# Attention-phase prefetch of the first round's node rows into a single T buffer, and its load semaphore

A Trainium2 kernel in raw Bass, reviewed for correctness before it was run.

## The reference

~~~python
import numpy as np
import jax
import jax.numpy as jnp
def _softmax(x, axis=-1):
    return jax.nn.softmax(x, axis=axis)
def _gelu(x):
    return jax.nn.gelu(x, approximate=True)
def _silu(x):
    return jax.nn.silu(x)
def _sigmoid(x):
    return jax.nn.sigmoid(x)
def _layernorm(x, axis=-1, eps=1e-05):
    m = jnp.mean(x, axis=axis, keepdims=True)
    v = jnp.var(x, axis=axis, keepdims=True)
    return (x - m) / jnp.sqrt(v + eps)
def _scatter_add(tgt, idx, src, axis=0):
    return tgt.at[idx].add(src)
def _segment_sum(src, seg, n):
    return jax.ops.segment_sum(src, seg, n)
kernel_name = 'mk_gps_d1_gnn_r8_ff7e29'
def setup_inputs(seed: int=0):
    np.random.seed(seed)
    _w = jnp.asarray
    def _rec_inputs():
        import jax
        import jax.numpy as jnp
        _gk = jax.random.key(seed)
        x = -0.0002117 + 1 * jax.random.normal(jax.random.fold_in(_gk, 1), (12500, 256), jnp.float32)
        src = jax.random.randint(jax.random.fold_in(_gk, 2), (200000,), 0, 12500, jnp.int32)
        dst = jax.random.randint(jax.random.fold_in(_gk, 3), (200000,), 0, 12500, jnp.int32)
        _o = jnp.argsort(dst, stable=True)
        src = src[_o]
        dst = dst[_o]
        edge_weight = jax.random.uniform(jax.random.fold_in(_gk, 12), (200000,), jnp.float32, 0.0, 1)
        return (x, src, dst, edge_weight)
    x, src, dst, edge_weight = _rec_inputs()
    def _L0_gnn_setup():
        import jax, jax.numpy as jnp
        import numpy as np
        N_NODES = 12500
        key = jax.random.key(seed)
        k1, k2, k3, k4 = jax.random.split(key, 4)
        inp = jax.random.normal(k1, (12500, 256), dtype=jnp.float32)
        edge_index = jax.random.randint(k2, (2, 400000), 0, N_NODES, dtype=jnp.int64)
        edge_weight = jax.random.uniform(k3, (400000,), dtype=jnp.float32)
        fan_in, fan_out = (256, 256)
        limit = float(np.sqrt(6.0 / (fan_in + fan_out)))
        weight = jax.random.uniform(k4, (256, 256), dtype=jnp.float32, minval=-limit, maxval=limit)
        return {'input': inp, 'edge_index': edge_index, 'edge_weight': edge_weight, 'weight': weight}
    _L0_gnn_all = _L0_gnn_setup()
    _L0_gnn_in = {k: v for k, v in _L0_gnn_all.items() if k in ('weight',)}
    del _L0_gnn_all
    def _L0_mix_setup():
        import jax, jax.numpy as jnp
        import numpy as np
        import math
        EMBED = 256
        HEADS = 4
        HEAD_DIM = EMBED // HEADS
        OUT_DIM = 256
        LN_EPS = 1e-05
        def _qkv_init(key):
            spread = math.sqrt(3.0 / EMBED)
            gain, delta = (0.01, 0.01)
            w = jax.random.uniform(key, (EMBED, EMBED), minval=-spread, maxval=spread) * gain
            return w + delta * jnp.eye(EMBED, dtype=w.dtype)
        def _layer_norm(x, g, b):
            mu = jnp.mean(x, axis=-1, keepdims=True)
            var = jnp.mean(jnp.square(x - mu), axis=-1, keepdims=True)
            return (x - mu) * jax.lax.rsqrt(var + LN_EPS) * g + b
        def _split_heads(x, B, S):
            return x.reshape(B, S, HEADS, HEAD_DIM).transpose(0, 2, 1, 3)
        key = jax.random.key(seed)
        ks = jax.random.split(key, 6)
        seq = jax.random.normal(ks[0], (4, 1024, EMBED), dtype=jnp.float32)
        wq = _qkv_init(ks[1])
        wk = _qkv_init(ks[2])
        wv = _qkv_init(ks[3])
        bound = 1.0 / math.sqrt(EMBED)
        wo = jax.random.uniform(ks[4], (OUT_DIM, EMBED), minval=-bound, maxval=bound)
        bo = jax.random.uniform(ks[5], (OUT_DIM,), minval=-bound, maxval=bound)
        ln_k_g = jnp.ones((HEAD_DIM,), jnp.float32)
        ln_k_b = jnp.zeros((HEAD_DIM,), jnp.float32)
        ln_v_g = jnp.ones((HEAD_DIM,), jnp.float32)
        ln_v_b = jnp.zeros((HEAD_DIM,), jnp.float32)
        return {'seq': seq, 'wq': wq, 'wk': wk, 'wv': wv, 'wo': wo, 'bo': bo, 'ln_k_g': ln_k_g, 'ln_k_b': ln_k_b, 'ln_v_g': ln_v_g, 'ln_v_b': ln_v_b}
    _L0_mix_all = _L0_mix_setup()
    _L0_mix_in = {k: v for k, v in _L0_mix_all.items() if k in ('wq', 'wk', 'wv', 'wo', 'bo', 'ln_k_g', 'ln_k_b', 'ln_v_g', 'ln_v_b')}
    del _L0_mix_all
    def _L0_ffn_setup():
        import jax, jax.numpy as jnp
        import numpy as np
        C = 256
        EPS = 1e-05
        N_ITERS = 30
        def _layernorm(x, w, bias):
            mu = jnp.mean(x, axis=-1, keepdims=True)
            var = jnp.mean(jnp.square(x - mu), axis=-1, keepdims=True)
            return (x - mu) * jax.lax.rsqrt(var + EPS) * w + bias
        key = jax.random.key(seed)
        kx, kw, kb, klw, klb = jax.random.split(key, 5)
        x = jax.random.normal(kx, (8, 256, C), dtype=jnp.float32)
        bound = 1.0 / np.sqrt(C)
        W = jax.random.uniform(kw, (C, C), minval=-bound, maxval=bound, dtype=jnp.float32)
        b = jax.random.uniform(kb, (C,), minval=-bound, maxval=bound, dtype=jnp.float32)
        ln_w = jnp.ones((C,), dtype=jnp.float32)
        ln_b = jnp.zeros((C,), dtype=jnp.float32)
        return {'x': x, 'ln_w': ln_w, 'ln_b': ln_b, 'W': W, 'b': b}
    _L0_ffn_all = _L0_ffn_setup()
    _L0_ffn_in = {k: v for k, v in _L0_ffn_all.items() if k in ('ln_w', 'ln_b', 'W', 'b')}
    del _L0_ffn_all
    return {'x': x, 'src': src, 'dst': dst, 'edge_weight': edge_weight, 'L0_gnn_weight': _L0_gnn_in['weight'], 'L0_mix_wq': _L0_mix_in['wq'], 'L0_mix_wk': _L0_mix_in['wk'], 'L0_mix_wv': _L0_mix_in['wv'], 'L0_mix_wo': _L0_mix_in['wo'], 'L0_mix_bo': _L0_mix_in['bo'], 'L0_mix_ln_k_g': _L0_mix_in['ln_k_g'], 'L0_mix_ln_k_b': _L0_mix_in['ln_k_b'], 'L0_mix_ln_v_g': _L0_mix_in['ln_v_g'], 'L0_mix_ln_v_b': _L0_mix_in['ln_v_b'], 'L0_ffn_ln_w': _L0_ffn_in['ln_w'], 'L0_ffn_ln_b': _L0_ffn_in['ln_b'], 'L0_ffn_W': _L0_ffn_in['W'], 'L0_ffn_b': _L0_ffn_in['b']}
def reference(x, src, dst, edge_weight, L0_gnn_weight, L0_mix_wq, L0_mix_wk, L0_mix_wv, L0_mix_wo, L0_mix_bo, L0_mix_ln_k_g, L0_mix_ln_k_b, L0_mix_ln_v_g, L0_mix_ln_v_b, L0_ffn_ln_w, L0_ffn_ln_b, L0_ffn_W, L0_ffn_b):
    import jax
    import jax.numpy as jnp
    def _L0_gnn_ref(input, edge_index, edge_weight, weight):
        import jax, jax.numpy as jnp
        import numpy as np
        N_NODES = 12500
        support = input @ weight
        src, dst = (edge_index[0], edge_index[1])
        msgs = support[src] * edge_weight[:, None]
        agg = jax.ops.segment_sum(msgs, dst, num_segments=N_NODES)
        return jax.nn.relu(agg)
    def _L0_mix_ref(seq, wq, wk, wv, wo, bo, ln_k_g, ln_k_b, ln_v_g, ln_v_b):
        import jax, jax.numpy as jnp
        import numpy as np
        import math
        EMBED = 256
        HEADS = 4
        HEAD_DIM = EMBED // HEADS
        OUT_DIM = 256
        LN_EPS = 1e-05
        def _qkv_init(key):
            spread = math.sqrt(3.0 / EMBED)
            gain, delta = (0.01, 0.01)
            w = jax.random.uniform(key, (EMBED, EMBED), minval=-spread, maxval=spread) * gain
            return w + delta * jnp.eye(EMBED, dtype=w.dtype)
        def _layer_norm(x, g, b):
            mu = jnp.mean(x, axis=-1, keepdims=True)
            var = jnp.mean(jnp.square(x - mu), axis=-1, keepdims=True)
            return (x - mu) * jax.lax.rsqrt(var + LN_EPS) * g + b
        def _split_heads(x, B, S):
            return x.reshape(B, S, HEADS, HEAD_DIM).transpose(0, 2, 1, 3)
        B, S, _ = seq.shape
        q = _split_heads(seq @ wq.T, B, S)
        k = _split_heads(seq @ wk.T, B, S)
        v = _split_heads(seq @ wv.T, B, S)
        k = _layer_norm(k, ln_k_g, ln_k_b)
        v = _layer_norm(v, ln_v_g, ln_v_b)
        kv = jnp.einsum('bhsd,bhse->bhde', k, v) / S
        ga = jnp.einsum('bhsd,bhde->bhse', q, kv)
        ga = ga.transpose(0, 2, 1, 3).reshape(B, S, EMBED)
        return ga @ wo.T + bo
    def _L0_ffn_ref(x, ln_w, ln_b, W, b):
        import jax, jax.numpy as jnp
        import numpy as np
        C = 256
        EPS = 1e-05
        N_ITERS = 30
        def _layernorm(x, w, bias):
            mu = jnp.mean(x, axis=-1, keepdims=True)
            var = jnp.mean(jnp.square(x - mu), axis=-1, keepdims=True)
            return (x - mu) * jax.lax.rsqrt(var + EPS) * w + bias
        def step(h, _):
            h = h + 0.01 * jnp.tanh(h)
            h = h * jax.nn.sigmoid(h)
            h = _layernorm(h, ln_w, ln_b)
            h = jnp.einsum('bsc,dc->bsd', h, W) + b
            return (h, None)
        x, _ = jax.lax.scan(step, x, None, length=N_ITERS)
        return x
    edge_index = jnp.stack([src, dst])
    xn = _layernorm(x, axis=-1)
    x = x + _L0_gnn_ref(xn, edge_index, edge_weight, L0_gnn_weight) + _L0_mix_ref(xn[None], L0_mix_wq, L0_mix_wk, L0_mix_wv, L0_mix_wo, L0_mix_bo, L0_mix_ln_k_g, L0_mix_ln_k_b, L0_mix_ln_v_g, L0_mix_ln_v_b)[0]
    x = x + _L0_ffn_ref(_layernorm(x, axis=-1)[None], L0_ffn_ln_w, L0_ffn_ln_b, L0_ffn_W, L0_ffn_b)[0]
    return x
_drawn_inputs = setup_inputs
def setup_inputs(seed=0):
    import zlib
    import numpy as np
    out = dict(_drawn_inputs(seed))
    spreads = {'L0_mix_ln_k_g': (1.0, 0.6),
     'L0_mix_ln_k_b': (0.0, 0.8),
     'L0_mix_ln_v_g': (1.0, 0.6),
     'L0_mix_ln_v_b': (0.0, 0.8),
     'L0_ffn_ln_w': (1.0, 0.2),
     'L0_ffn_ln_b': (0.0, 0.1)}
    factors = {'L0_mix_wq': 8.0, 'L0_mix_wk': 8.0, 'L0_mix_wv': 8.0, 'L0_mix_wo': 8.0, 'L0_mix_bo': 4.023}
    for name, (base, spread) in spreads.items():
        noise = np.random.default_rng([zlib.crc32(name.encode()), seed]).standard_normal(out[name].shape)
        drawn = base * np.exp(spread * noise) if base else spread * noise
        out[name] = jnp.asarray(drawn.astype(out[name].dtype))
    for name, factor in factors.items():
        out[name] = (out[name] * factor).astype(out[name].dtype)
    return out
~~~

## The kernel before

This version passed the check below.

Parts that the change does not touch are left out, as marked.

~~~python
from contextlib import ExitStack
import concourse.bass as bass
from concourse import mybir
F32 = mybir.dt.float32
F32R = mybir.dt.float32r
I32 = mybir.dt.int32
ALU = mybir.AluOpType
ACT = mybir.ActivationFunctionType
AX_X = mybir.AxisListType.X
N, D, E = 12500, 256, 200000
HEADS, HD = 4, 64
STEPS = 30
EPS = 1e-5
R = 125
TILES = N // R
KC = 17
CAP = KC * 128
QUADS = 5
QT = 4
ROUND = QT * QUADS
ROUNDS = TILES // ROUND
SLOTS = 3 * QUADS
TRIPS = STEPS // 3
EARLY_G = 22
EARLY_X = ROUND
G_TRIPS = (TILES - EARLY_G) // 2
LAST_G = G_TRIPS // TRIPS
assert EARLY_G + 2 * G_TRIPS == TILES and LAST_G == ROUNDS - 2 and G_TRIPS == LAST_G * TRIPS + TRIPS - 1
A_ROWS = N // 128
A_DEEP = 4
A_GROUPS = A_ROWS // A_DEEP
A_RING = 4
A_LOOPS = A_GROUPS // A_RING
A_HALF = A_LOOPS // 2
A_REST = N - A_ROWS * 128
assert A_GROUPS * A_DEEP + 1 == A_ROWS and A_LOOPS * A_RING == A_GROUPS and 0 < A_REST <= 128
KV_STEPS = 10
K_RING = 5
LAST_B = TILES // KV_STEPS - 1
UC = 125
BLOCKS, BLOCK = 125, 1600
# ... lines 42 to 57 left out
G_A = grouped((2, 3, 2, 2, 2, 2, 2, 2))
G_B = grouped((2, 3, 2, 3, 2, 3, 2))
A_FIRST, B_FIRST = 0, len(G_A)
HOT_LAG, MUL_LAG = 1, 2
A_TAIL, B_TAIL = 10, 2
# ... lines 63 to 66 left out
B_G = [Plan(KV_STEPS, 0, spread(KC, 4), 1, 1, (4, 5, 6, 6)), Plan(KV_STEPS, 4, spread(KC, 4), 1, 1, (8, 9, 9, 9))]
SPLIT = (0, 1, 2, 4, 5, 6, 8, 9, 10, 12, 13)
X_AT = (0, 6)
BY_ACT = (0, 1, 2)
BY_POOL = (3,)
def build(nc, x, src, dst, ew, w_gnn, wq, wk_t, wv_t, wo_t, bo, gk, bk, gv, bv, ln_w, ln_b, wf_t, bf, out):
    xn_d = nc.dram_tensor("xn_d", [N, D], F32).ap()
    x1_d = nc.dram_tensor("x1_d", [N, D], F32).ap()
    gen_d = nc.dram_tensor("gen_d", [N + R, D], F32).ap()
    def rows(t, tile, n=1):
        return t[bass.ds(tile * R, n * R), :].rearrange("(t p) f -> p t f", p=R)
    def deep(t, first, n):
        return t[0:A_ROWS * 128, :].rearrange("(p t) f -> p t f", t=A_ROWS)[:, bass.ds(first, n), :]
    ctx = ExitStack()
    with ctx:
        def sb(name, shape, dt=F32):
            return ctx.enter_context(nc.sbuf_tensor(name, shape, dt))
        made = {}
        def S(name):
            if name not in made:
                made[name] = ctx.enter_context(nc.semaphore(name))
            return made[name]
        ident = sb("ident", [128, 128])
        ones = sb("ones", [128, 128])
        iota_i = sb("iota_i", [128, R], I32)
# ... lines 92 to 168 left out
        x_mv = sb("x_mv", [128, 2])
        x_ve = sb("x_ve", [128, 1])
        x_rs = sb("x_rs", [128, 1])
        first = ExitStack()
        def sb_first(name, shape, dt=F32):
            return first.enter_context(nc.sbuf_tensor(name, shape, dt))
        d_blk = sb_first("d_blk", [128, BLOCK], I32)
        d_nxt = sb_first("d_nxt", [128, BLOCK], I32)
        d_cmp = sb_first("d_cmp", [128, BLOCK])
        d_row = (d_blk, d_nxt)
        a_x = [sb_first(f"a_x{b}", [128, A_DEEP, D]) for b in range(A_RING)]
        a_n = [sb_first(f"a_n{b}", [128, A_DEEP, D]) for b in range(A_RING)]
        a_st = [sb_first(f"a_st{b}", [128, A_DEEP, 3]) for b in range(A_RING)]
        a_ve = [sb_first(f"a_ve{b}", [128, A_DEEP]) for b in range(A_RING)]
        a_sh = [sb_first(f"a_sh{b}", [128, A_DEEP]) for b in range(A_RING)]
        a_rs = [sb_first(f"a_rs{b}", [128, A_DEEP]) for b in range(A_RING)]
        z_x = sb_first("z_x", [128, 2, D])
        z_n = sb_first("z_n", [128, 2, D])
        z_st = sb_first("z_st", [128, 2, 3])
        z_ve = sb_first("z_ve", [128, 2])
        z_sh = sb_first("z_sh", [128, 2])
        z_rs = sb_first("z_rs", [128, 2])
        first.close()
        T = [sb(f"T{q}", [128, QT, D]) for q in range(QUADS)]
        h_next = sb("h_next", [128, ROUND, D])
        x_cur = sb("x_cur", [128, ROUND, D])
        st = [sb(f"st{q}", [128, QT, 3]) for q in range(QUADS)]
        ve = [sb(f"ve{q}", [128, QT]) for q in range(QUADS)]
        rs = [sb(f"rs{q}", [128, QT]) for q in range(QUADS)]
        sh = [sb(f"sh{q}", [128, QT]) for q in range(QUADS)]
        plain = ExitStack()
        v_full = [plain.enter_context(nc.sbuf_tensor(f"v_full{b}", [128, 2, 4 * R], F32)) for b in range(2)]
        plain.close()
        v_high = [sb(f"v_high{b}", [128, 2, 4 * R], F32R) for b in range(2)]
        v_low = [sb(f"v_low{b}", [128, 2, 4 * R], F32R) for b in range(2)]
        TR = ctx.enter_context(nc.psum_tensor("TR", [128, 2, 512], F32))
        MM = [ctx.enter_context(nc.psum_tensor(f"MM{b}", [128, 2, 512], F32)) for b in range(2)]
        AGG = ctx.enter_context(nc.psum_tensor("AGG", [128, 512], F32))
        XB = ctx.enter_context(nc.psum_tensor("XB", [128, 512], F32))
        K_TR = [TR[:, 0, :], TR[:, 1, :]]
        K_MM = [MM[0][:, 0, :], MM[1][:, 0, :]]
        K_ACC = [MM[0][:, 1, :], MM[1][:, 1, :]]
        def lane(t, q):
            return t[0:R, q * QT:(q + 1) * QT, :]
        def product(b):
            return MM[b][0:R].rearrange("p k (t f) -> p (k t) f", f=D)
        dst_blocks = dst.rearrange("(b k) -> b k", k=BLOCK)
# ... lines 216 to 237 left out
        def _(sp):
# ... lines 239 to 245 left out
            def a_store(i, b):
                sp.wait_ge(S("a_normed"), i * A_RING + (b + 1))
                sp.dma_start(deep(xn_d, i * (A_RING * A_DEEP) + b * A_DEEP, A_DEEP), a_n[b][:]).then_inc(S(f"a_stored{b}"), 16)
            with sp.Fori(0, A_LOOPS - 1) as i:
                for b in range(A_RING):
# ... lines 251 to 254 left out
            sp.wait_ge(S("a_normed"), A_GROUPS + 1)
            sp.dma_start(deep(xn_d, A_ROWS - 1, 1), z_n[:, 0:1, :]).then_inc(S("z_stored"), 16)
            sp.dma_start(xn_d[A_ROWS * 128:N, :], z_n[0:A_REST, 1, :]).then_inc(S("z_stored"), 16)
            sp.wait_ge(S("offsets_ready"), 1)
            n_u = sp.value_load(off_row[0:1, TILES:TILES + 1], min_val=1, max_val=E // UC)
            with sp.Fori(0, n_u) as i:
                sp.wait_ge(S("u_added"), i * 16)
                sp.dma_start(u_src[0:UC], src[bass.ds(i * UC, UC)].unsqueeze(1)).then_inc(S("u_loaded"), 16)
                sp.dma_start(u_dst[0:UC], dst[bass.ds(i * UC, UC)].unsqueeze(1)).then_inc(S("u_loaded"), 16)
                sp.dma_start(u_w[0:UC], ew[bass.ds(i * UC, UC)].unsqueeze(1)).then_inc(S("u_loaded"), 16)
                sp.dma_start(u_row[0:UC], dst[bass.ds(i * UC, UC)].partition_broadcast(UC)).then_inc(S("u_loaded"), 16)
            def g_load(j, e, before):
                if before is not None:
# ... lines 268 to 270 left out
                    sp.wait_ge(S("edge_scalars_ready"), before * 2)
                off = sp.value_load(off_row[0:1, bass.ds(j, 1)], min_val=0, max_val=E - CAP)
                for t, a in ((src_cur, src), (dst_cur, dst), (w_cur, ew)):
                    sp.dma_start(t[e][:], a[bass.ds(off, CAP)].rearrange("(p k) -> p k", k=KC)).then_inc(S(f"edges_loaded{e}"), 16)
            def g_uncovered(j):
                sp.wait_ge(S("messages_copied"), j)
                carry(sp)
                row = sp.value_load(gen_row[0:1, bass.ds(j, 1)], min_val=0, max_val=N - R)
                sp.dma_start(g_u[0:R], gen_d[bass.ds(row, R), :]).then_inc(S("g_uncovered_loaded"), 16)
            def g_inputs(j):
                sp.wait_ge(S("g_done"), j)
                sp.dma_start(g_x[0:R], x[bass.ds(j * R, R), :]).then_inc(S("g_inputs_loaded"), 16)
            def x_load(i, use):
                if use is not None:
                    sp.wait_ge(S("xb_transposed"), use + 1)
                    carry(sp)
                sp.dma_start(x_n[0:R], xn_d[bass.ds(i * R + EARLY_X * R, R), :]).then_inc(S("x_rows_loaded"), 16)
            def x_store(i):
                sp.wait_ge(S("x_summed"), i + 1)
                sp.dma_start(x1_d[bass.ds(i * R + EARLY_X * R, R), :], x_1[0:R]).then_inc(S("x_sum_stored"), 16)
            def out_store(r, q):
                sp.wait_ge(S("out_ready"), r * QUADS + (q + 1))
                carry(sp)
                sp.dma_start(rows(out, r * ROUND + QT * q, QT), lane(x_cur, q)).then_inc(S(f"out_stored{q}"), 16)
            def load_x(r, q):
                sp.wait_ge(S(f"out_stored{q}"), r * 16 + 16)
                carry(sp)
                sp.wait_ge(S("x_sum_stored"), r * (ROUND * 16) + ROUND * 16)
                carry(sp)
                sp.dma_start(lane(x_cur, q), rows(x1_d, r * ROUND + (ROUND + QT * q), QT)).then_inc(S(f"x_cur_loaded{q}"), 16)
            for b in range(A_RING):
                sp.wait_ge(S(f"a_stored{b}"), 16 * A_LOOPS)
            sp.wait_ge(S("z_stored"), 32)
            sp.wait_ge(S("u_added"), n_u * 16)
            def k_load(t, b):
                sp.dma_start(k_x[b][0:R], xn_d[bass.ds(t * R, R), :]).then_inc(S(f"k_loaded{b}"), 16)
            for b in range(K_RING):
                k_load(b, b)
            def b_trip(i, last):
                for s in range(KV_STEPS):
                    t = i * KV_STEPS + s
                    if s == B_G[0].first + 5:
                        g_load(i * 2 + 2, 0, i * 2 + 1)
                    if s == B_G[1].first + 5:
                        g_load(i * 2 + 3, 1, i * 2 + 2)
                    if s == 0:
                        g_uncovered(i * 2)
                        g_inputs(i * 2)
                    if not (last and s + K_RING >= KV_STEPS):
                        sp.wait_ge(S("k_transposed"), t + 1)
                        k_load(t + K_RING, s % K_RING)
                    if s == B_G[0].read + 1:
                        g_uncovered(i * 2 + 1)
                        g_inputs(i * 2 + 1)
            for g in range(2):
                g_load(g, g, None)
            with sp.Fori(0, LAST_B) as i:
                b_trip(i, False)
            b_trip(LAST_B, True)
            for q in range(QUADS):
                sp.dma_start(T[q][0:R], rows(xn_d, QT * q, QT)).then_inc(S(f"early_rows_loaded{q}"), 16)
            g_uncovered(EARLY_G - 2)
            g_inputs(EARLY_G - 2)
            x_load(0, None)
            g_load(EARLY_G, 0, EARLY_G - 1)
            g_uncovered(EARLY_G - 1)
            g_inputs(EARLY_G - 1)
            def f_trip(t, h, r, u, end, g, xx, last):
                if g:
                    g_load(t * 2 + (EARLY_G + 1), 1, t * 2 + EARLY_G)
                    g_uncovered(t * 2 + EARLY_G)
                if xx:
                    x_load(t * 2 + 1, xb_use(t, 0))
                    x_store(t * 2)
                if g:
                    g_inputs(t * 2 + EARLY_G)
                if xx:
                    if not (end and not g):
                        x_load(t * 2 + 2, xb_use(t, 2))
                    x_store(t * 2 + 1)
                if g:
                    g_load(t * 2 + (EARLY_G + 2), 0, t * 2 + (EARLY_G + 1))
                    g_uncovered(t * 2 + (EARLY_G + 1))
                    g_inputs(t * 2 + (EARLY_G + 1))
# ... lines 355 to 365 left out
        def _(pool):
            pool.memset(d_nxt[:], 1 << 20).then_inc(S("dst_next_filled"), 1)
            pool.memset(ident[:], 0.0).then_inc(S("pool_own"), 1)
            pool.memset(below[:], 0.0).then_inc(S("pool_own"), 1)
            pool.iota(iota_i[:], pattern=[[1, R]], base=0, channel_multiplier=0).then_inc(S("iotas_made"), 1)
# ... lines 371 to 373 left out
            pool.wait_ge(S("pool_own"), 2)
            pool.affine_select(out=ident[:], in_=ident[:], compare_op=ALU.not_equal, fill=1.0, base=0,
                               pattern=[[-1, 128]], channel_multiplier=1).then_inc(S("masks_made"), 1)
            pool.affine_select(out=below[:], in_=below[:], compare_op=ALU.is_ge, fill=1.0, base=0,
                               pattern=[[1, R]], channel_multiplier=-1).then_inc(S("masks_made"), 1)
            pool.wait_ge(S("blocks_found"), 1)
            for k in range(2):
                pool.indirect_dma_start(d_row[k][0:TILES, :], None, dst_blocks,
                                        bass.IndirectOffsetOnAxis(ap=blk_i[0:TILES, k:k + 1], axis=0)).then_inc(S("blocks_gathered"), 16)
            def rstd(out_, var, n, after, value, done, p=R):
                pool.wait_ge(S(after), value)
# ... lines 385 to 397 left out
            with pool.Fori(0, n_u) as i:
                pool.wait_ge(S("u_loaded"), i * 64 + 64)
                carry(pool)
                pool.indirect_dma_start(u_g[0:UC, :], None, xn_d,
                                        bass.IndirectOffsetOnAxis(ap=u_src[0:UC, 0:1], axis=0)).then_inc(S("u_gathered"), 16)
                pool.wait_ge(S("u_rows_ready"), i + 1)
                carry(pool)
                pool.indirect_dma_start(gen_d, bass.IndirectOffsetOnAxis(ap=u_idx[0:UC, 0:1], axis=0), u_r[0:UC, :], None,
                                        compute_op=ALU.add).then_inc(S("u_added"), 16)
                pool.wait_ge(S("u_added"), i * 16 + 16)
            def gather(j, c, e, loads):
# ... lines 409 to 411 left out
                carry(pool)
                pool.indirect_dma_start(gat[c][:], None, xn_d, bass.IndirectOffsetOnAxis(ap=src_cur[e][:, c:c + 1], axis=0)).then_inc(S(f"gathered{c}"), 16)
            def b_trip(i, last):
                for s in range(KV_STEPS):
# ... lines 416 to 423 left out
            for q in range(QUADS):
                for c in spread(KC, QUADS)[q]:
                    gather(EARLY_G - 1, c, 1, 48 * (EARLY_G // 2))
                rstd(rs[q][0:R], ve[q][0:R], QT, "early_variance", q + 1, "early_rstd")
            def x_sum(i, e):
                pool.wait_ge(S("x_sum_stored"), i * 16)
                pool.wait_ge(S("x_normed"), i)
                pool.wait_ge(S("g_done"), i + EARLY_X + 1)
                pool.wait_ge(S("attention_copied"), i + 1)
                pool.tensor_tensor(x_1[0:R], x_r[0:R], g_out[e][0:R], ALU.add).then_inc(S("x_summed"), 1)
            def g_add_uncovered(j):
                pool.wait_ge(S("g_uncovered_loaded"), j * 16 + 16)
                pool.wait_ge(S("sums_copied"), j - (EARLY_G - 2))
                pool.tensor_tensor(g_agg[0:R], g_c[0:R], g_u[0:R], ALU.add).then_inc(S("messages_copied"), 1)
            def g_add_x(j, e):
                pool.wait_ge(S("g_inputs_loaded"), j * 16 + 16)
                pool.wait_ge(S("relu_done"), j - (EARLY_G - 2))
                pool.wait_ge(S("x_summed"), j - EARLY_X - 1)
                pool.tensor_tensor(g_out[e][0:R], g_r[0:R], g_x[0:R], ALU.add).then_inc(S("g_done"), 1)
            def x_rstd(i):
                rstd(x_rs[0:R], x_ve[0:R], 1, "x_variance", i + 1, "x_rstd")
            def f_rstd(n, q):
                rstd(rs[q][0:R], ve[q][0:R], QT, "variance", n + 1, "rstd")
            def f_norm(n, q):
                pool.wait_ge(S("shifts"), n + 1)
                carry(pool)
                for t in BY_POOL:
                    last = pool.tensor_scalar(T[q][0:R, t, :], T[q][0:R, t, :], rs[q][0:R, t:t + 1], sh[q][0:R, t:t + 1], ALU.mult, ALU.add)
                last.then_inc(S("normed_by_pool"), 1)
            f_rstd(0, 0)
            f_norm(0, 0)
            f_rstd(1, 1)
            f_norm(1, 1)
            f_rstd(2, 2)
            def f_trip(t, h, r, u, end, g, xx, last):
                for s in range(SLOTS):
                    n = t * SLOTS + s
                    if not (last and s + 2 >= SLOTS):
                        f_norm(n + 2, (s + 2) % QUADS)
                    if g:
                        first_tile, second_tile = chunks_at(s, 0)
                        for c in first_tile:
                            gather(t * 2 + EARLY_G, c, 0, t * 48 + 48 * (EARLY_G // 2 + 1))
                        for c in second_tile:
                            gather(t * 2 + (EARLY_G + 1), c, 1, t * 48 + 48 * (EARLY_G // 2 + 1))
                    if xx and s == B_TAIL:
                        g_add_uncovered(t * 2 + (EARLY_G - 1))
                    if g and s == A_TAIL:
                        g_add_uncovered(t * 2 + EARLY_G)
                    if xx and s == B_TAIL + 3:
                        g_add_x(t * 2 + (EARLY_G - 1), 1)
# ... lines 475 to 485 left out
        def _(act):
# ... lines 487 to 496 left out
            def a_norm(i, b):
                act.wait_ge(S("a_shifts"), i * A_RING + (b + 1))
                act.wait_ge(S(f"a_stored{b}"), i * 16)
                for t in range(A_DEEP):
                    last = nc.scalar.activation(a_n[b][:, t, :], a_x[b][:, t, :], ACT.Identity, bias=a_sh[b][:, t:t + 1], scale=a_rs[b][:, t:t + 1])
                last.then_inc(S("a_normed"), 1)
            with act.Fori(0, A_HALF) as i:
# ... lines 504 to 516 left out
            with act.Fori(0, n_zero) as i:
                act.dma_start(rows(gen_d, i * 2, 2), zeros[0:R]).then_inc(S("zeroed"), 16)
            with act.Fori(A_HALF, A_LOOPS) as i:
                for b in range(A_RING):
                    a_norm(i, b)
            act.wait_ge(S("a_shifts"), A_GROUPS + 1)
            for t in range(2):
                last = nc.scalar.activation(z_n[:, t, :], z_x[:, t, :], ACT.Identity, bias=z_sh[:, t:t + 1], scale=z_rs[:, t:t + 1])
            last.then_inc(S("a_normed"), 1)
            def xb_copy(v, raised):
                act.wait_ge(S("xb_transposed"), v + 1)
                nc.scalar.activation(xb_t[:].rearrange("p b r -> p (b r)"), XB[:, 0:2 * R], ACT.Copy, bias=1.0 if raised else 0.0).then_inc(S("xb_copied"), 1)
            def x_copy(i, use):
                act.wait_ge(S("x_summed"), i)
# ... lines 531 to 543 left out
            def k_square(t, b):
# ... lines 545 to 547 left out
                act.wait_ge(S("k_squares_summed"), t + 1)
                nc.scalar.activation(k_sd[b][0:R], k_ss[0:R], ACT.Sqrt, bias=eps_col[0:R, 0:1], scale=1.0 / HD).then_inc(S("k_deviation"), 1)
            k_copy(0, 0)
            k_copy(1, 1)
# ... lines 552 to 564 left out
            with act.Fori(0, LAST_B) as i:
                b_trip(i, False)
            b_trip(LAST_B, True)
            def early_norm(q):
                act.wait_ge(S("early_shifts"), q + 1)
                for t in range(QT):
                    last = nc.scalar.activation(h_next[0:R, q * QT + t, :], x_cur[0:R, q * QT + t, :], ACT.Identity,
                                                bias=sh[q][0:R, t:t + 1], scale=rs[q][0:R, t:t + 1])
                last.then_inc(S("early_normed"), 1)
            def early_copy(q):
                act.wait_ge(S("early_transposed"), q + 1)
                if q >= 2:
                    act.wait_ge(S("early_multiplied"), q - 1)
                nc.scalar.activation(v_full[q % 2][:], TR[:, :, 0:4 * R], ACT.Copy, bias=1.0).then_inc(S("early_copied"), 1)
            early_copy(0)
            xb_copy(EARLY_G - 2, False)
            early_copy(1)
            for q in range(QUADS):
                if q + 2 < QUADS:
                    early_copy(q + 2)
                early_norm(q)
            def tanh(n, q, b):
                act.wait_ge(S("multiplied"), n + 1 - QUADS)
                nc.scalar.activation(T[q][0:R], product(b), ACT.Tanh).then_inc(S("tanh_done"), 1)
            def tanh_first(q, ready, value, transposed):
                act.wait_ge(S(ready), value)
                act.wait_ge(S(*transposed[:1]), transposed[1])
                nc.scalar.activation(T[q][0:R], lane(h_next, q), ACT.Tanh).then_inc(S("tanh_done"), 1)
            def silu(n, q):
                act.wait_ge(S("u_done"), n + 1)
                nc.scalar.activation(T[q][0:R], T[q][0:R], ACT.Silu).then_inc(S("silu_done"), 1)
            def norm(n, q):
                act.wait_ge(S("shifts"), n + 1)
                for t in BY_ACT:
                    last = nc.scalar.activation(T[q][0:R, t, :], T[q][0:R, t, :], ACT.Identity, bias=sh[q][0:R, t:t + 1], scale=rs[q][0:R, t:t + 1])
                last.then_inc(S("normed"), 1)
            def copy_t(n, b, split, multiplied):
                if multiplied is not None:
                    act.wait_ge(S("multiplied"), multiplied)
                act.wait_ge(S("transposed"), n + 1)
                nc.scalar.activation((v_high if split else v_full)[b][:], TR[:, :, 0:4 * R], ACT.Copy, bias=1.0).then_inc(S("transposed_copied"), 1)
            def tanh_early(q):
                tanh_first(q, "early_normed", q + 1, ("early_transposed", q + 1))
            tanh_early(0)
            tanh_early(1)
            silu(0, 0)
            tanh_early(2)
            silu(1, 1)
            norm(0, 0)
            tanh_early(3)
            silu(2, 2)
            copy_t(0, 0, 0 in SPLIT, None)
            norm(1, 1)
            tanh_early(4)
            def f_trip(t, h, r, u, end, g, xx, last):
                for s in range(SLOTS):
                    n = t * SLOTS + s
                    if xx and s == B_TAIL:
# ... lines 623 to 649 left out
                    if end and s + QUADS >= SLOTS:
                        q = s % QUADS
                        tanh_first(q, "x_normed", r * ROUND + QT * (q + 1), ("transposed", n + 1))
                    else:
                        tanh(n + QUADS, s % QUADS, (h + s) % 2)
            trips_of_f(act, f_trip)
        @block.vector
        def _(dve):
# ... lines 658 to 678 left out
            link(v.tensor_copy(p_t[0:BLOCKS, 12:13], d_blk[0:BLOCKS, 0:1]))
            v.tensor_scalar(heads[0:BLOCKS, 0:BLOCKS], ident[0:BLOCKS, 0:BLOCKS], p_t[0:BLOCKS, 12:13], None, ALU.mult).then_inc(S("heads_ready"), 1)
            link(v.tensor_tensor(d_cmp[0:BLOCKS, :], d_nxt[0:BLOCKS, :], d_blk[0:BLOCKS, :], ALU.is_lt))
            link(v.tensor_reduce(p_t[0:BLOCKS, 9:10], d_cmp[0:BLOCKS, :], AX_X, ALU.add))
# ... lines 683 to 720 left out
            link(v.tensor_scalar(p_t[0:TILES, 10:11], p_t[0:TILES, 6:7], float(E - CAP), None, ALU.min))
            v.tensor_scalar(heads[0:TILES, 0:TILES], ident[0:TILES, 0:TILES], p_t[0:TILES, 10:11], None, ALU.mult).then_inc(S("windows_ready"), 1)
            dve.wait_ge(S("windows_spread"), 1)
            v.tensor_copy(off_row[0:1, 0:TILES], XB[0:1, 128:128 + TILES]).then_inc(S("windows_copied"), 1)
# ... lines 725 to 779 left out
            def g_scalars(j, e, loads):
                dve.wait_ge(S(f"edges_loaded{e}"), loads)
                dve.wait_ge(S("hot_ready"), j * KC)
                v.tensor_scalar(d_loc[:], dst_cur[e][:], base_f[:, bass.ds(j, 1)], None, ALU.subtract).then_inc(S("edge_scalars_ready"), 1)
                v.tensor_scalar(w_loc[:], w_cur[e][:], ok_col[:, 0:1], None, ALU.mult).then_inc(S("edge_scalars_ready"), 1)
            def g_hot(j, c):
# ... lines 786 to 814 left out
            def b_trip(i, last):
                for s in range(KV_STEPS):
# ... lines 817 to 827 left out
                    for g in range(2):
                        if B_G[g].copy == s:
                            g_copy(i * 2 + g)
                        if B_G[g].read == s:
                            g_read(i * 2 + g, i * 2 + g, x_cur[0:R, bass.ds(i * 2 + g, 1), :].rearrange("p t f -> p (t f)"))
            with dve.Fori(0, LAST_B) as i:
                b_trip(i, False)
# ... lines 835 to 875 left out
            def x_var(i):
                dve.wait_ge(S("x_mean"), i + 1)
                v.tensor_scalar(x_ve[0:R], x_mv[0:R, 1:2], EPS, None, ALU.add).then_inc(S("x_variance"), 1)
            def x_norm(i, at):
                dve.wait_ge(S("x_rstd"), i + 1)
                v.tensor_scalar(h_next[0:R, bass.ds(at, 1), :].rearrange("p t f -> p (t f)"), x_1[0:R], x_mv[0:R, 0:1], x_rs[0:R, 0:1],
                                ALU.subtract, ALU.mult).then_inc(S("x_normed"), 1)
            def quad_stats(q, rows_, done):
                for t in range(0, QT, 2):
                    last = v.bn_stats(st[q][0:R, t:t + 2].rearrange("p t k -> p (t k)"), rows_[:, t:t + 2, :].rearrange("p t f -> p f t"))
                last.then_inc(S(done), 1)
            def quad_var(q, after, value, done):
                dve.wait_ge(S(after), value)
                v.tensor_scalar(ve[q][0:R], st[q][0:R, :, 2], 1.0 / D, EPS, ALU.mult, ALU.add).then_inc(S(done), 1)
            def quad_shift(q, after, value, done):
                dve.wait_ge(S(after), value)
                v.scalar_tensor_tensor(out=sh[q][0:R], in0=st[q][0:R, :, 1], scalar=-1.0, in1=rs[q][0:R], op0=ALU.mult, op1=ALU.mult).then_inc(S(done), 1)
            dve.wait_ge(S("g_done"), EARLY_X)
            for q in range(QUADS):
                dve.wait_ge(S("early_multiplied"), q + 1)
                v.tensor_tensor(lane(x_cur, q), product(q % 2), lane(x_cur, q), ALU.add).then_inc(S("early_summed"), 1)
                dve.wait_ge(S("early_summed"), q + 1)
                quad_stats(q, lane(x_cur, q), "early_stats")
                quad_var(q, "early_stats", q + 1, "early_variance")
                if q == 1:
                    g_read(EARLY_G - 2, EARLY_G - 2, g_out[0][0:R])
                    g_scalars(EARLY_G - 1, 1, 48 * (EARLY_G // 2))
                if q >= 1:
                    quad_shift(q - 1, "early_rstd", q, "early_shifts")
                    for c in spread(KC - len(G_B[-1]), QUADS - 1)[q - 1]:
                        g_hot(EARLY_G - 1, c)
            quad_shift(QUADS - 1, "early_rstd", QUADS, "early_shifts")
            def f_sum(n, q, h):
                dve.wait_ge(S("tanh_done"), n + 1)
                v.scalar_tensor_tensor(out=T[q][0:R], in0=T[q][0:R], scalar=0.01, in1=h, op0=ALU.mult, op1=ALU.add).then_inc(S("u_done"), 1)
            def f_stats(n, q):
                dve.wait_ge(S("silu_done"), n + 1)
                quad_stats(q, T[q][0:R], "stats")
                quad_var(q, "stats", n + 1, "variance")
            def f_shift(n, q):
                quad_shift(q, "rstd", n + 1, "shifts")
            def f_low(n, b):
                dve.wait_ge(S("transposed_copied"), n + 1)
                v.scalar_tensor_tensor(out=v_low[b][:], in0=TR[:, :, 0:4 * R], scalar=1.0, in1=v_high[b][:], op0=ALU.add, op1=ALU.subtract).then_inc(S("low_ready"), 1)
            def f_end(n, q, b, r):
                dve.wait_ge(S(f"x_cur_loaded{q}"), r * 16)
                dve.wait_ge(S("multiplied"), n + 1)
                v.tensor_tensor(lane(x_cur, q), product(b), lane(x_cur, q), ALU.add).then_inc(S("out_ready"), 1)
            f_sum(0, 0, lane(h_next, 0))
            f_sum(1, 1, lane(h_next, 1))
            f_stats(0, 0)
            f_sum(2, 2, lane(h_next, 2))
            f_shift(0, 0)
            f_stats(1, 1)
            f_sum(3, 3, lane(h_next, 3))
            f_shift(1, 1)
            if 0 in SPLIT:
                f_low(0, 0)
            f_stats(2, 2)
            f_shift(2, 2)
            f_sum(4, 4, lane(h_next, 4))
            def f_trip(t, h, r, u, end, g, xx, last):
                for s in range(SLOTS):
# ... lines 939 to 968 left out
                    if end and s + QUADS >= SLOTS:
                        f_end(n, q, b, r)
                        if not last:
                            dve.wait_ge(S("x_normed"), r * ROUND + QT * (q + 1))
                            f_sum(n + QUADS, q, lane(h_next, q))
                    else:
                        f_sum(n + QUADS, q, product(b))
            trips_of_f(dve, f_trip)
        @block.tensor
        def _(pe):
            mm, tp = nc.tensor.matmul, nc.tensor.transpose
            pe.sem_inc(S("chunks_multiplied"), KC)
            pe.wait_ge(S("ones_made"), 1)
# ... lines 982 to 1005 left out
            def xb_transpose(rows_, read, value):
                pe.wait_ge(S(read), value)
                for b in range(2):
                    last = tp(XB[:, b * R:(b + 1) * R], rows_[0:R, b * 128:(b + 1) * 128], ident[0:R, 0:R])
                last.then_inc(S("xb_transposed"), 1)
            def xb_multiply(w, use):
# ... lines 1012 to 1021 left out
            def k_transpose(loads, s):
                b, c = s % 2, s % K_RING
                pe.wait_ge(S(f"k_loaded{c}"), loads * 16)
                for h in range(2):
                    last = tp(K_TR[b][:, h * R:(h + 1) * R], k_x[c][0:R, h * 128:(h + 1) * 128], ident[0:R, 0:R])
                last.then_inc(S("k_transposed"), 1)
            def k_project(t, b, normed):
# ... lines 1029 to 1069 left out
            for hp in range(2):
                last = mm(K_TR[0][:, 256 + hp:257 + hp], k_sum[0:R, D + hp * 128:D + (hp + 1) * 128], ones[0:R, 0:1], start=True, stop=True)
            last.then_inc(S("sums_spread"), 1)
            pe.wait_ge(S("kv_ready"), 4)
            for hp in range(2):
                mm(K_MM[hp][:, 0:D], kv_t[:, hp, :], w_wo[:, hp, :], start=True, stop=True).then_inc(S("kv_wo_done"), 1)
            for c in range(KC // 2):
                g_chunk(EARLY_G - 2, c, "messages_copied", EARLY_G - 2)
            pe.wait_ge(S("kv_wo_copied"), 2)
            for b in range(2):
                for hp in range(2):
                    last = mm(K_TR[b][:, 0:D], w_wq[:, hp, b * 128:(b + 1) * 128], t1[:, hp, :], start=hp == 0, stop=hp == 1)
                last.then_inc(S("mix_done"), 1)
            for c in range(KC // 2, KC):
                g_chunk(EARLY_G - 2, c, "messages_copied", EARLY_G - 2)
            pe.wait_ge(S("mix_copied"), 2)
            for b in range(2):
                last = mm(K_MM[0][:, 0:D], ones[:], w_mix[:, b, :], start=b == 0, stop=b == 1)
            last.then_inc(S("mix_summed"), 1)
            def quad_transpose(q, done):
                for t in range(QT):
                    for h in range(2):
                        at = (t * 2 + h) % 4 * R
                        last = tp(TR[:, t // 2, at:at + R], T[q][0:R, t, h * 128:(h + 1) * 128], ident[0:R, 0:R])
                last.then_inc(S(done), 1)
            def quad_multiply(b, parts, done):
                for t in range(QT):
                    products = [(rows_[:, t // 2, (t * 2 + h) % 4 * R:((t * 2 + h) % 4 + 1) * R], w[:, h, :]) for h in range(2) for rows_, w in parts]
                    for k, (rows_, w) in enumerate(products):
                        last = mm(MM[b][0:R, t // 2, t % 2 * D:(t % 2 + 1) * D], rows_, w, start=k == 0, stop=k == len(products) - 1)
                last.then_inc(S(done), 1)
            def early_transpose(q):
                pe.wait_ge(S(f"early_rows_loaded{q}"), 16)
                if q >= 1:
                    pe.wait_ge(S("early_copied"), q)
                quad_transpose(q, "early_transposed")
            early_transpose(0)
            g_transpose(EARLY_G - 2, "g_done", EARLY_G - 2)
            pe.wait_ge(S("mix_ready"), 2)
            for q in range(QUADS):
                if q + 1 < QUADS:
                    early_transpose(q + 1)
                pe.wait_ge(S("early_copied"), q + 1)
                if q >= 2:
                    pe.wait_ge(S("early_summed"), q - 1)
                quad_multiply(q % 2, ((v_full[q % 2], w_mix),), "early_multiplied")
                if q == 0:
                    xb_multiply(w_agg, EARLY_G - 2)
            for k in range(len(G_B) - MUL_LAG):
                for c in G_B[k]:
                    g_chunk(EARLY_G - 1, c, "messages_copied", EARLY_G - 1)
            pe.wait_ge(S("early_copied"), QUADS)
            pe.wait_ge(S("early_summed"), QUADS)
            def f_transpose(n, q, lows):
                if lows is not None:
                    pe.wait_ge(S("low_ready"), lows)
# ... lines 1126 to 1129 left out
            def f_multiply(n, b, outs, low):
# ... lines 1131 to 1135 left out
                else:
                    pe.wait_ge(S("u_done"), n + (QUADS - 1))
                if low is None:
                    quad_multiply(b, ((v_full[b], w_plus),), "multiplied")
# ... lines 1140 to 1176 left out
_INS = ["x", "src", "dst", "ew", "w_gnn", "wq", "wk_t", "wv_t", "wo_t", "bo", "gk", "bk", "gv", "bv", "ln_w", "ln_b", "wf_t", "bf"]
def kernel(**inputs):
# ... lines 1179 to 1191 left out
    for name in _INS:
        t = _np.ascontiguousarray(laid[name])
        arrays[f"in_{name}"] = t
        args.append(nc.dram_tensor(f"in_{name}", t.shape, _mybir.dt.from_np(t.dtype), kind="ExternalInput").ap())
    args.append(nc.dram_tensor("out_rows", (N, D), _mybir.dt.float32, kind="ExternalOutput").ap())
# ... lines 1197 to 1200 left out
~~~

## The change

The five per-quad buffers `T0` to `T4` become one tile `T` of `[128, ROUND, D]`, addressed by `lane(T, q)` or by row `q * QT + t`. With one tile, a loop-variable slice can address it, so the 20 tiles of normalised rows that the early phase needs are loaded two per trip inside `b_trip`, hidden under the ten key/value trips. The five-DMA burst after the loop goes away. One semaphore, `early_rows_loaded`, counts the loads, and each quad waits for the count that its own four tiles bring it to.

~~~diff
--- before.py
+++ after.py
@@ -188,9 +188,9 @@
         z_ve = sb_first("z_ve", [128, 2])
         z_sh = sb_first("z_sh", [128, 2])
         z_rs = sb_first("z_rs", [128, 2])
         first.close()
-        T = [sb(f"T{q}", [128, QT, D]) for q in range(QUADS)]
+        T = sb("T", [128, ROUND, D])
         h_next = sb("h_next", [128, ROUND, D])
         x_cur = sb("x_cur", [128, ROUND, D])
         st = [sb(f"st{q}", [128, QT, 3]) for q in range(QUADS)]
         ve = [sb(f"ve{q}", [128, QT]) for q in range(QUADS)]
@@ -308,8 +308,10 @@
                 k_load(b, b)
             def b_trip(i, last):
                 for s in range(KV_STEPS):
                     t = i * KV_STEPS + s
+                    if s == 2:
+                        sp.dma_start(T[0:R, bass.ds(i * 2, 2), :], rows(xn_d, i * 2, 2)).then_inc(S("early_rows_loaded"), 16)
                     if s == B_G[0].first + 5:
                         g_load(i * 2 + 2, 0, i * 2 + 1)
                     if s == B_G[1].first + 5:
                         g_load(i * 2 + 3, 1, i * 2 + 2)
@@ -326,10 +328,8 @@
                 g_load(g, g, None)
             with sp.Fori(0, LAST_B) as i:
                 b_trip(i, False)
             b_trip(LAST_B, True)
-            for q in range(QUADS):
-                sp.dma_start(T[q][0:R], rows(xn_d, QT * q, QT)).then_inc(S(f"early_rows_loaded{q}"), 16)
             g_uncovered(EARLY_G - 2)
             g_inputs(EARLY_G - 2)
             x_load(0, None)
             g_load(EARLY_G, 0, EARLY_G - 1)
@@ -447,9 +447,9 @@
             def f_norm(n, q):
                 pool.wait_ge(S("shifts"), n + 1)
                 carry(pool)
                 for t in BY_POOL:
-                    last = pool.tensor_scalar(T[q][0:R, t, :], T[q][0:R, t, :], rs[q][0:R, t:t + 1], sh[q][0:R, t:t + 1], ALU.mult, ALU.add)
+                    last = pool.tensor_scalar(T[0:R, q * QT + t, :], T[0:R, q * QT + t, :], rs[q][0:R, t:t + 1], sh[q][0:R, t:t + 1], ALU.mult, ALU.add)
                 last.then_inc(S("normed_by_pool"), 1)
             f_rstd(0, 0)
             f_norm(0, 0)
             f_rstd(1, 1)
@@ -584,20 +584,20 @@
                     early_copy(q + 2)
                 early_norm(q)
             def tanh(n, q, b):
                 act.wait_ge(S("multiplied"), n + 1 - QUADS)
-                nc.scalar.activation(T[q][0:R], product(b), ACT.Tanh).then_inc(S("tanh_done"), 1)
+                nc.scalar.activation(lane(T, q), product(b), ACT.Tanh).then_inc(S("tanh_done"), 1)
             def tanh_first(q, ready, value, transposed):
                 act.wait_ge(S(ready), value)
                 act.wait_ge(S(*transposed[:1]), transposed[1])
-                nc.scalar.activation(T[q][0:R], lane(h_next, q), ACT.Tanh).then_inc(S("tanh_done"), 1)
+                nc.scalar.activation(lane(T, q), lane(h_next, q), ACT.Tanh).then_inc(S("tanh_done"), 1)
             def silu(n, q):
                 act.wait_ge(S("u_done"), n + 1)
-                nc.scalar.activation(T[q][0:R], T[q][0:R], ACT.Silu).then_inc(S("silu_done"), 1)
+                nc.scalar.activation(lane(T, q), lane(T, q), ACT.Silu).then_inc(S("silu_done"), 1)
             def norm(n, q):
                 act.wait_ge(S("shifts"), n + 1)
                 for t in BY_ACT:
-                    last = nc.scalar.activation(T[q][0:R, t, :], T[q][0:R, t, :], ACT.Identity, bias=sh[q][0:R, t:t + 1], scale=rs[q][0:R, t:t + 1])
+                    last = nc.scalar.activation(T[0:R, q * QT + t, :], T[0:R, q * QT + t, :], ACT.Identity, bias=sh[q][0:R, t:t + 1], scale=rs[q][0:R, t:t + 1])
                 last.then_inc(S("normed"), 1)
             def copy_t(n, b, split, multiplied):
                 if multiplied is not None:
                     act.wait_ge(S("multiplied"), multiplied)
@@ -906,12 +906,12 @@
                         g_hot(EARLY_G - 1, c)
             quad_shift(QUADS - 1, "early_rstd", QUADS, "early_shifts")
             def f_sum(n, q, h):
                 dve.wait_ge(S("tanh_done"), n + 1)
-                v.scalar_tensor_tensor(out=T[q][0:R], in0=T[q][0:R], scalar=0.01, in1=h, op0=ALU.mult, op1=ALU.add).then_inc(S("u_done"), 1)
+                v.scalar_tensor_tensor(out=lane(T, q), in0=lane(T, q), scalar=0.01, in1=h, op0=ALU.mult, op1=ALU.add).then_inc(S("u_done"), 1)
             def f_stats(n, q):
                 dve.wait_ge(S("silu_done"), n + 1)
-                quad_stats(q, T[q][0:R], "stats")
+                quad_stats(q, lane(T, q), "stats")
                 quad_var(q, "stats", n + 1, "variance")
             def f_shift(n, q):
                 quad_shift(q, "rstd", n + 1, "shifts")
             def f_low(n, b):
@@ -1089,18 +1089,18 @@
             def quad_transpose(q, done):
                 for t in range(QT):
                     for h in range(2):
                         at = (t * 2 + h) % 4 * R
-                        last = tp(TR[:, t // 2, at:at + R], T[q][0:R, t, h * 128:(h + 1) * 128], ident[0:R, 0:R])
+                        last = tp(TR[:, t // 2, at:at + R], T[0:R, q * QT + t, h * 128:(h + 1) * 128], ident[0:R, 0:R])
                 last.then_inc(S(done), 1)
             def quad_multiply(b, parts, done):
                 for t in range(QT):
                     products = [(rows_[:, t // 2, (t * 2 + h) % 4 * R:((t * 2 + h) % 4 + 1) * R], w[:, h, :]) for h in range(2) for rows_, w in parts]
                     for k, (rows_, w) in enumerate(products):
                         last = mm(MM[b][0:R, t // 2, t % 2 * D:(t % 2 + 1) * D], rows_, w, start=k == 0, stop=k == len(products) - 1)
                 last.then_inc(S(done), 1)
             def early_transpose(q):
-                pe.wait_ge(S(f"early_rows_loaded{q}"), 16)
+                pe.wait_ge(S("early_rows_loaded"), 16 * (QT // 2) * (q + 1))
                 if q >= 1:
                     pe.wait_ge(S("early_copied"), q)
                 quad_transpose(q, "early_transposed")
             early_transpose(0)
~~~

## The check

The check is the build for the chip, then a run in the instruction-level simulator with its race detector on. The run must end, and the outputs must be finite and agree with the reference within bounds. The ways it can end:

A. it passes
B. a data race: two accesses to the same memory (SBUF, PSUM or DRAM) that nothing orders, a PSUM bank conflict among them
C. a semaphore race: a wait that different increments can meet, or an increment or clear that is not ordered with a wait and can change what the wait sees
D. deadlock or hang: instructions wait on each other for ever, whether the build finds the cycle, the simulator stops, or the run times out
E. NaN or inf turns up in an output or on the way
F. wrong values: finite, but they differ from the reference by more than the check allows
G. a read of memory that was never written or still holds another tile's data, or an access out of bounds
H. the build refuses the kernel: no space, an operand or instruction that the hardware rules do not allow, or a check of the builder such as low-precision accumulation
I. the chip stops the program with an error

## The review, before the run

**Semaphore `early_rows_loaded` (least trust).** Before, each quad had its own semaphore, one DMA and one wait for 16. Now `b_trip` issues `sp.dma_start(T[0:R, bass.ds(i * 2, 2), :], rows(xn_d, i * 2, 2)).then_inc(S("early_rows_loaded"), 16)`. Nine trips run in `Fori(0, LAST_B)` and one more is `b_trip(LAST_B, True)`. That is ten DMAs, 160 counts and tiles 0 to 19.

PE waits for `16 * (QT // 2) * (q + 1)`, which is 32, 64, 96, 128 and 160. The totals agree and nothing starves. Quad q is filled by DMAs 2q and 2q+1.

The order of completion is the open question. In the lines shown, SP waits between two T loads on `k_transposed`, `edge_scalars_ready`, `messages_copied` and `g_done`. None of these depends on a T load having landed by way of `early_rows_loaded`, and no engine waits on `early_rows_loaded` until PE reaches `early_transpose(0)`, after the key/value loop. No wait on this semaphore therefore orders the increments of the ten DMAs against one another.

The Trainium skill's page on DMA says that completion is not FIFO per issuing engine, and that in-flight transfers sharing a semaphore can fill one another's count. So 32 can be made of increments from DMAs 2 and 3, or of parts of many. The waits for 64, 96 and 128 are equally ambiguous; only 160 covers everything. In practice the early loads finish long before PE looks, so values would probably be right, but an ordering check judges the guarantee and not the timing.

Elsewhere the visible code avoids this pattern. `k_loaded{b}`, `a_stored{b}`, `x_cur_loaded{q}` and `out_stored{q}` are split per buffer. `z_stored` is waited on for its full total. `x_sum_stored` has its next DMA issued only after the previous count was consumed, through `x_summed`.

**T's memory against the first phase.** T starts where the `first` stack started and takes 20 × 1024 = 20480 bytes, the same span as the five old tiles. It lies over `d_blk`, `d_nxt`, `d_cmp` (19200 bytes) and 1280 bytes of `a_x0`. The load moves earlier, but before `b_trip` SP has waited for `offsets_ready`, every `a_stored{b}` and `z_stored`. The `d_*` readers on DVE are linked and come before the offsets. `a_x0` is last read before the `a_normed` that SP's stores waited for. This looks safe, although parts of the chain are not shown.

**T against other users.** Nothing shown in the key/value phase reads or writes T; `g_read` writes `x_cur`. ACT overwrites lane q only after `early_transposed` reaches q+1. In the later rounds each T access keeps the waits it had.

**Source `xn_d`.** All of its stores are awaited before the first `k_load`, hence before the T loads. Safe.

**Indices and shapes.** `rows(xn_d, i * 2, 2)` is `[125, 2, 256]`, which matches the slice of T. The largest start is 18, and 18 + 2 = 20 is in bounds. `lane(T, q)` is `t[0:R, q*QT:(q+1)*QT, :]`, the same shape as the old `T[q][0:R]`. The single-tile uses on ACT, Pool and PE all become `q * QT + t`. No stale `T[q]` remains in the visible lines.

**Build.** An SBUF destination with a register offset is new for SP's DMAs. The offset is in the free dimension only and bounded by the loop. SBUF space is unchanged and four semaphores are freed. Small risk.

**Deadlock.** The T DMA has no wait of its own, and all its increments are issued before PE needs them. Safe.

**Numerics.** The arithmetic and its order are unchanged.

Chances: A 13%, B 9%, C 70%, D 1%, E 1%, F 1%, G 1%, H 4%, I 0%.

Forecast: C.

## The result

The version failed with a semaphore race.

~~~text
SemaphoreRace: PE (I-14886) waits for semaphore $128 early_rows_loaded >= 32, which can be met by SP (I-289) (incremented it to 16), SP (I-289) (incremented it to 32) and also by SP (I-289) (incremented it to 144), SP (I-514) (incremented it to 160): on hardware the wait may pass after either.
~~~

## The repair

A later version passed the same check. Against the failing version:

~~~diff
--- before.py
+++ after.py
@@ -1093,19 +1093,19 @@
                         last = tp(TR[:, t // 2, at:at + R], T[0:R, q * QT + t, h * 128:(h + 1) * 128], ident[0:R, 0:R])
                 last.then_inc(S(done), 1)
             def quad_multiply(b, parts, done):
                 for t in range(QT):
                     products = [(rows_[:, t // 2, (t * 2 + h) % 4 * R:((t * 2 + h) % 4 + 1) * R], w[:, h, :]) for h in range(2) for rows_, w in parts]
                     for k, (rows_, w) in enumerate(products):
                         last = mm(MM[b][0:R, t // 2, t % 2 * D:(t % 2 + 1) * D], rows_, w, start=k == 0, stop=k == len(products) - 1)
                 last.then_inc(S(done), 1)
             def early_transpose(q):
-                pe.wait_ge(S("early_rows_loaded"), 16 * (QT // 2) * (q + 1))
+                pe.wait_ge(S("early_rows_loaded"), 16 * (ROUND // 2))
                 if q >= 1:
                     pe.wait_ge(S("early_copied"), q)
                 quad_transpose(q, "early_transposed")
             early_transpose(0)
             g_transpose(EARLY_G - 2, "g_done", EARLY_G - 2)
             pe.wait_ge(S("mix_ready"), 2)
             for q in range(QUADS):
                 if q + 1 < QUADS:
                     early_transpose(q + 1)
~~~

## Why

**The fault.** Two lines make it together. In `b_trip`, SP issues `sp.dma_start(T[0:R, bass.ds(i * 2, 2), :], rows(xn_d, i * 2, 2)).then_inc(S("early_rows_loaded"), 16)`. In `early_transpose`, PE waits with `pe.wait_ge(S("early_rows_loaded"), 16 * (QT // 2) * (q + 1))`. The wait treats a count as a list of which loads have landed. A shared count only tells how many increments have arrived.

**The arithmetic.** `TILES` is 100 and `KV_STEPS` is 10, so `LAST_B` is 9. The loop runs `b_trip` nine times and `b_trip(LAST_B, True)` runs it once more. With 16 per load the loop reaches 144 and the peeled trip 160. These are the last two increments in the message, "SP (I-289) (incremented it to 144), SP (I-514) (incremented it to 160)". So I-289 is the load inside the loop and I-514 the load of the peeled trip.

Quad 0 needs tiles 0 to 3, which are trips 0 and 1, and waits for 32. Any two completed loads make 32. The message gives both ends of that choice: the first two increments, or the ninth and tenth. The second pair brings tiles 16 to 19, which belong to quad 4.

**Why nothing orders the loads.** A wait between trips for the previous T load's count on `early_rows_loaded` would force the order. There is no such wait. SP's waits in `b_trip`, as far as its lines are shown, are on `k_transposed`, `messages_copied`, `g_done` and `edge_scalars_ready`. In the lines shown, only PE waits on `early_rows_loaded`, first in `early_transpose(0)`, which stands after the key/value phase. The increments of all ten loads are then unordered against one another when the wait is evaluated.

The version before had one semaphore and one DMA per quad, `early_rows_loaded{q}`, waited on at 16. That wait could be met in one way only.

**The repair.** One line changes: the wait becomes `16 * (ROUND // 2)`, which is 160, the sum of all ten loads. No proper subset of the increments reaches 160, so the wait has one meaning: every row of `T` has landed. That includes the rows of whichever quad is being transposed. For q = 1 to 4 the same wait is already met. This cures the fault, because the data that `quad_transpose` reads is covered by the wait.

The cost is that quad 0 now waits for the last load too. That load is issued at `s == 2` of the tenth trip, with the rest of that trip still to come, so the loss should be small. No timing is shown.

**What is unrelated.** The merge of `T0` to `T4` into one `T`, the `lane(T, q)` and `q * QT + t` addressing, and the earlier placement of the loads all stay in the repaired version, and it passes.

**What is not settled.** The message names only the wait for 32. By the same arithmetic the waits for 64, 96 and 128 are ambiguous as well, and only 160 was sound; no run shows them one by one. Whether any value was ever wrong in the failing version is not shown either. A semaphore per quad, each waited on at the full 32 of its own two loads, might keep the finer waits, though the single load instruction inside the loop raises only one semaphore and would have to be split (not run).

## On a chip

The Trainium skill's page on DMA says that completion is not FIFO per issuing engine and that in-flight DMAs sharing one semaphore can satisfy a wait before an earlier one has landed, with stale data observed on trn2. By that page's rule a load whose slowest dimension is 125 uses 5 engines and the sequencer adds the other 11 counts at issue, so ten issued loads alone give 110, which is more than 32, 64 and 96, if the access pattern reaches the chip as written. Harm is still unlikely in this kernel, since the loads are issued well before PE looks; it was not run.

## The review in hindsight

The review was right, in both letter and place. The deciding step was to ask, after the totals had agreed, whether any wait on `early_rows_loaded` came between one T load and the next. It listed SP's waits between the loads, found that "None of these depends on a T load having landed" by way of `early_rows_loaded`, and found that PE first looks at the semaphore after the loop.

From there it concluded that "32 can be made of increments from DMAs 2 and 3", which is the kind of alternative the message prints, there with the last two increments. It also noted that "only 160 covers everything", and 160 is the value the repair waits for.

Comparing with `k_loaded{b}`, `z_stored` and `x_sum_stored` was useful: each of these is split per buffer, waited on for its total, or paced by a consumer, and the new semaphore was none of the three. Its other safe findings on bounds, shapes and the source `xn_d` agree with the repaired version passing with those lines unchanged.

## What to carry to other kernels

When several DMAs that can be in flight together increment one semaphore, then of the waits on that semaphore only the one for their full total says which data has landed; a partial count can be made up of increments from any of them. Check this whenever per-buffer semaphores are merged into one or a burst of loads is moved into a loop. For each partial wait, look for a wait that orders one load behind the full count of the one before. If there is none, wait for the total of all the loads issued on that semaphore, or keep a semaphore per buffer and wait there for the total of the loads in flight on it.
